# A change to a kernel

A Trainium2 kernel in raw Bass. Each change is traced through the code before it is run; then its result is given, and at the end why.

## The inputs

From the reference program:

~~~python
kernel_name = 'mk_gnn_resnorm_d4_gnn_r8_aa80c3'
~~~

The reference program's inputs, by name, type and shape:

~~~text
x: float32 [256, 768]
src: int32 [4352]
dst: int32 [4352]
edge_type_3: int32 [4352]
edge_type_34: int32 [4352]
L0_gnn_query_embs: float32 [8, 64, 768]
L0_gnn_W_rel1: float32 [3, 768, 768]
L0_gnn_W_root1: float32 [768, 768]
L0_gnn_b1: float32 [768]
L0_gnn_W_rel2: float32 [3, 768, 768]
L0_gnn_W_root2: float32 [768, 768]
L0_gnn_b2: float32 [768]
L0_gnn_Wg: float32 [768, 1536]
L0_gnn_bg: float32 [768]
L0_gnn_Wq: float32 [768, 1536]
L0_gnn_bq: float32 [768]
L1_gnn_W: float32 [768, 768]
L1_gnn_b: float32 [768]
L2_gnn_W1: float32 [3, 768, 768]
L2_gnn_q1: float32 [768, 4]
L2_gnn_k1: float32 [768, 4]
L2_gnn_b1: float32 [768]
L2_gnn_W2: float32 [3, 768, 768]
L2_gnn_q2: float32 [768, 1]
L2_gnn_k2: float32 [768, 1]
L2_gnn_b2: float32 [768]
L3_gnn_W_rel: float32 [34, 768, 768]
L3_gnn_W_root: float32 [768, 768]
L3_gnn_b_rgcn: float32 [768]
L3_gnn_W_gcn: float32 [768, 768]
L3_gnn_b_gcn: float32 [768]
~~~

## The kernel

This version passes the check below. Parts that the changes do not touch are left out, as marked.

~~~python
from contextlib import ExitStack
from itertools import product
import concourse.bass as bass
from concourse import mybir
P = 128
F32 = mybir.dt.float32
F32R = mybir.dt.float32r
BF16 = mybir.dt.bfloat16
I32 = mybir.dt.int32
ALU = mybir.AluOpType
ACT = mybir.ActivationFunctionType
AX = mybir.AxisListType
NODES, FEAT, EDGES = 256, 768, 4352
NT = NODES // P
KC = FEAT // P
EC = EDGES // P
HALF = FEAT // 2
# ... lines 18 to 33 left out
R3, R34 = 3, 34
HEADS1 = 4
SLOPE, MASKED = 0.2, 1e30
CAP = 2 * P
THIRD = FEAT // 3
# ... lines 39 to 42 left out
def build(nc, A):
    with ExitStack() as ctx:
        def sb(name, shape, dt=F32):
            return ctx.enter_context(nc.sbuf_tensor(name, shape, dt))
        def sem(name):
            return ctx.enter_context(nc.semaphore(name))
        PS = ctx.enter_context(nc.psum_tensor("PS", [P, 8, 512], F32))
        at_w = (nc.sbuf_base + 63) // 64 * 64
        W = [sb(f"W{i}", [P, KC, FEAT]) for i in range(2)]
        WR = [nc.alloc_sbuf_tensor_at(f"WR{i}", [P, KC, FEAT], F32R, offset=at_w + i * KC * FEAT * 4) for i in range(2)]
        xN, xT = sb("xN", [P, NT, FEAT]), sb("xT", [P, KC, NODES])
        xTR = nc.alloc_sbuf_tensor_at("xTR", [P, KC, NODES], F32R, offset=at_w + (2 * KC + NT) * FEAT * 4)
        at_h = (nc.sbuf_base + 63) // 64 * 64
# ... lines 56 to 62 stand in the diff
        ctx.enter_context(nc.sbuf_tensor("stretch", [P, 111 * 256], F32))
        def put(name, shape, dt, at):
            return nc.alloc_sbuf_tensor_at(name, shape, dt, offset=base + int(at * 1024))
        MT = [put(f"MT{i}", [P, KC, NODES], F32, 6 * i) for i in range(2)]
        CNT = put("CNT", [P, R3, NT, NODES], F32, 12)
        NRM = put("NRM", [P, R3, NT, NODES], F32, 18)
        arena = put("arena", [P, 14848], F32, 41)
        selmem = put("selmem", [P, 3072], F32, 99)
        ident, ones = sb("ident", [P, P]), sb("ones", [P, P])
        iota1, iotab = sb("iota1", [P, NODES]), sb("iotab", [P, NODES], BF16)
        relid = sb("relid", [P, R34])
        keys = sb("keys", [P, 4, EC], I32)
# ... lines 75 to 81 stand in the diff
        sd, rstd = sb("sd", [P, NT]), sb("rstd", [P, NT])
        eps = sb("eps", [P, 1])
        dinv = sb("dinv", [P, NT])
        nmax, first_exp = sb("nmax", [P, 8]), sb("first_exp", [P, 1])
        zsum, zinv = sb("zsum", [P, 8]), sb("zinv", [P, 8])
        def view(t, at, n, dt=F32):
            v = t[:, at:at + n]
            return v if dt == F32 else v.bitcast(dt)
        QH = [put(f"QH{h}", [P, UNITS, GATE_B, THIRD], F32R, 24 + 24 * h) for h in range(2)]
        SIGS, SIGP = (view(arena, 7936 + 1024 * i, 1024) for i in range(2))
        PRD = [view(arena, 9984 + 1024 * i, 1024) for i in range(2)] + [put(f"PRD{i}", [P, 1024], F32, 92 + 4 * i)[:] for i in (2, 3)]
        PRDP = [put(f"PRDP{i}", [P, 1024], F32, 4 * i)[:] for i in range(2)]
        QD = [view(arena, 12032 + 1024 * i, 1024) for i in range(2)]
        qiT, tanhT = put("qiT", [P, KC, NODES], F32, 100)[:], MT[0][:]
# ... lines 96 to 102 left out
        def query_sums(t, j, h):
            return tiles3(3 * t)[QLEN * j + HQ * h:QLEN * j + HQ * h + HQ]
        def node_rows(part, b):
            return QH[0][64 + BN * part:64 + BN * part + BN, :, b, :].rearrange("p (t q) f -> p t q f", t=NT)
        E = [put(f"E{i}", [P, EC, NODES], BF16, 72 + 17 * i)[:] for i in range(2)]
        WL = [[put(f"WL{x}{b}", [P, KC, 2, P], F32R, 72 + 12 * b + 6 * i) for b in range(2)] for i, x in enumerate(("hi", "lo"))]
        def third_turned(Wm, q):
# ... lines 110 to 115 stand in the diff
        WT = [[put(f"WT{x}{b}", [P, KC, THIRD], F32R, 12 + 12 * b + 6 * i) for b in range(2)] for i, x in enumerate(("hi", "lo"))]
        PT = [view(arena, 12288 + 768 * i, 768).rearrange("p (c n) -> p c n", c=R3 * NT) for i in range(2)]
        SEL = put("SEL", [P, QUADS, P], F32R, 96)
        RED = view(selmem, 11 * 256, 256).rearrange("p (i m) -> p i m", i=QUADS)
        CN = view(selmem, 0, 1536).rearrange("p (t c) -> p t c", t=NT)
        NM = view(selmem, 1536, 1536).rearrange("p (t c) -> p t c", t=NT)
        OH = view(arena, 7936, 1156).rearrange("p (r c) -> p r c", r=R34)
        RUN = view(arena, 9092, 1156)
        KEEP = view(arena, 10248, 1156)
        OHB = view(arena, 11404, 578, BF16).rearrange("p (r c) -> p r c", r=R34)
        PRES, INCL, SLOT1 = (hN[0:R34, 0, 256 * i:256 * i + 256] for i in range(3))
        SLOTB = hN[0:R34, 1, 0:128].bitcast(BF16)
        WS = [[put(f"W{x}{q}", [P, KC, HALF], F32R, 41 + 18 * q + 9 * i) for q in range(3)] for i, x in enumerate(("hi", "lo"))]
        MS = [[put(f"M{x}{b}", [P, KC, NODES], F32R, (95 if b else 0) + 6 * i) for b in range(2)] for i, x in enumerate(("hi", "lo"))]
        XS = [nc.alloc_sbuf_tensor_at(f"X{x}", [P, NT, FEAT], F32R, offset=at_h + 6144 * i) for i, x in enumerate(("hi", "lo"))]
        BB = put("BB", [P, NT * NODES], F32R, 12)
        CT = [put(f"CT{j}", [P, NODES], F32R, 14 + j) for j in range(2)]
        YS = [[put(f"Y{x}{b}", [P, HALF], F32R, 16 + 3 * b + 1.5 * i) for b in range(2)] for i, x in enumerate(("hi", "lo"))]
        OS = [put(f"OS{j}", [P, 2, NODES], BF16, 22 + j) for j in range(2)]
        OT = [put(f"OT{j}", [P, 2, P], BF16, 107 + 0.5 * j) for j in range(2)]
# ... lines 136 to 141 left out
        KS = sb("KS", [P, 2 * R34, 2])
        t34f = sb("t34f", [P, 3, EC])
        offs = sb("offs", [P, R34])
        UT = sb("UT", [P, P])
        pidx1, onesb = sb("pidx1", [P, 1]), sb("onesb", [P, 1], BF16)
        bad, flag = sb("bad", [P, 2]), sb("flag", [P, 1], I32)
        rcs, rcm = sb("rcs", [P, 2, 2]), sb("rcm", [P, 2])
# ... lines 149 to 153 left out
        keys_in, x_in, bg_in, small_in, out_done = (sem(n) for n in ("keys_in", "x_in", "bg_in", "small_in", "out_done"))
# ... lines 155 to 182 left out
        cn_turned, cn_copied, cn_ready = sem("cn_turned"), sem("cn_copied"), sem("cn_ready")
        rows_done, xT_dve, hT_act, hT_dve, evicted = (sem(n) for n in ("rows_done", "xT_dve", "hT_act", "hT_dve", "evicted"))
        wl_hi, wl_ready, wl_used = sem("wl_hi"), sem("wl_ready"), sem("wl_used")
        hs_hi, hs_ready, mt_hi = sem("hs_hi"), sem("hs_ready"), sem("mt_hi")
        wt_hi, wt_ready, wt_used, ts_ready = sem("wt_hi"), sem("wt_ready"), sem("wt_used"), sem("ts_ready")
        xr_copied, xr_turned, xrT_copied = sem("xr_copied"), sem("xr_turned"), sem("xrT_copied")
        qk_done, qk_copied, qkn_done, qkn_copied = sem("qk_done"), sem("qk_copied"), sem("qkn_done"), sem("qkn_copied")
# ... lines 190 to 198 stand in the diff
                             "flag_ready"))
        tab_out, slots_in, rel_in, relt_ready = (sem(n) for n in ("tab_out", "slots_in", "rel_in", "relt_ready"))
        rows_looked, slot_found, place_ready, sort_done = (sem(n) for n in ("rows_looked", "slot_found", "place_ready", "sort_done"))
        xs_hi, xs_ready, oh_ready, b_done, bb_ready, c_done, rc_max, rc_ready = (
            sem(n) for n in ("xs_hi", "xs_ready", "oh_ready", "b_done", "bb_ready", "c_done", "rc_max", "rc_ready"))
        msum_done, ms_hi, ms_ready, w_hi, w_lo, y_done, y_hi, y_ready, scat_done, ct_ready = (
            sem(n) for n in ("msum_done", "ms_hi", "ms_ready", "w_hi", "w_lo", "y_done", "y_hi", "y_ready", "scat_done", "ct_ready"))
        turned = lambda a: a.rearrange("(t p) n -> p t n", t=KC)
        WgT, WqT = A["WgT"], A["WqT"]
        gate_w = [WgT[0:FEAT], WqT[0:FEAT], WqT[FEAT:]]
        stream = [WgT[FEAT:], A["W_root1"]] + [A["W_rel1"][r] for r in range(R3)] + gate_w
        stream += [A["W_root2"]] + [A["W_rel2"][r] for r in range(R3)] + gate_w
        stream += [A["L1_W"]] + [A["W1"][r] for r in range(R3)] + [A["W2"][r] for r in range(R3)] + [A["L3_root"]]
# ... lines 212 to 215 left out
        def _(sp):
            for i, n in enumerate(("src", "dst", "t3", "t34")):
                sp.dma_start(keys[:, i, :], A[n].rearrange("(p c) -> p c", c=EC)).then_inc(keys_in, 16)
            def queries(g, u, h):
                for j in range(4):
                    sp.dma_start(QD[h][HQ * j:HQ * j + HQ, :], A["qU"][u, HQ * h:HQ * h + HQ]).then_inc(qd_in[h], 16)
            for m, w in enumerate(stream):
# ... lines 223 to 237 left out
                if m < 2:
                    sp.dma_start(qT[m][:], turned(A["qT"])[:, :, m * NODES:(m + 1) * NODES]).then_inc(q_in[m], 16)
# ... lines 240 to 244 left out
                if m == 0:
                    for q in range(3):
                        cols = slice(q * THIRD, (q + 1) * THIRD)
                        sp.dma_start(W[0][:, :, cols], turned(w)[:, :, cols]).then_inc(w_in[0] if q == 2 else first_in[q], 16)
                else:
                    sp.dma_start(W[m % 2][:], turned(w)).then_inc(w_in[m % 2], 16)
            for n in range(2 * R34):
# ... lines 252 to 258 left out
                sp.dma_start(W[(FIRST34 + r) % 2][:, :, cols], turned(A["L3_rel"][r])[:, :, cols]).then_inc(rel_w_in[r % 2][q], 16)
            m = FIRST34 + R34
            sp.wait_ge(w_lo, 2 * R34 - 2)
            sp.dma_start(W[m % 2][:], turned(A["L3_gcn"])).then_inc(w_in[m % 2], 16)
            for t in range(NT):
                sp.wait_ge(ln_done, 2 * 3 + t + 1)
                sp.dma_start(A["out"][t * P:(t + 1) * P, :], xN[:, t, :]).then_inc(out_done, 16)
            sp.wait_ge(out_done, 16 * NT)
        @block.gpsimd
        def _(pool):
            steps = [0]
            def then(ins):
                steps[0] += 1
                ins.then_inc(pool_step, 1)
                pool.wait_ge(pool_step, steps[0])
# ... lines 274 to 276 left out
            pool.dma_start(biasN[:, 5, :], A["bg"].partition_broadcast(P)).then_inc(bg_in, 16)
# ... lines 278 to 294 left out
            pool.dma_start(xN[:], A["x"].rearrange("(t p) f -> p t f", p=P)).then_inc(x_in, 16)
            pool.dma_start(xT[:], turned(A["xT"])).then_inc(x_in, 16)
            def third_lo_first(w):
                part = third_turned(WR[(1 + w // 3) % 2], w % 3)
                pool.wait_ge(wr_hi, w + 1)
                nc.gpsimd.tensor_tensor(part, third_turned(W[(1 + w // 3) % 2], w % 3), WH[(w + 1) % 3][:].bitcast(F32),
                                        ALU.subtract).then_inc(wr_ready, 1)
            third_lo_first(0)
            third_lo_first(1)
            pool.wait_ge(cnt_summed, R3)
            pool.dma_start(RELT[:], A["t34"].partition_broadcast(R34)).then_inc(rel_in, 16)
# ... lines 306 to 313 stand in the diff
            pool.dma_start(slot_tabb.rearrange("(r n) -> r n", r=R34), SLOTB).then_inc(tab_out, 16)
            for w in range(9, 12):
                third_lo_first(w)
            pool.wait_ge(wr_used, 3 * (R3 + 1))
            for i, n in enumerate(("b_gcn", "L1_b", "L2_b1", "L2_b2", "b_rgcn")):
                pool.dma_start(biasN[:, i, :], A[n].partition_broadcast(P)).then_inc(small_in, 16)
            for g in range(2):
                pool.wait_ge(hg_ready, GATE_B * (g + 1))
                pool.dma_start(QH[1][64:P], QH[0][64:P]).then_inc(hg_copied, 16)
                for c in range(2, STEPS, 4):
                    u, h, k = c // UB, c // QUADS % 2, by_pool(c)
                    if c % QUADS == 2:
                        pool.wait_ge(qd_in[h], 64 * (g * UNITS + u + 1))
                    pool.wait_ge(attn_done, g * STEPS + c + 1)
# ... lines 328 to 333 stand in the diff
        @block.tensor
        def _(pe):
            def weights(m):
                pe.wait_ge(w_in[m % 2], 16 * (m // 2 + 1))
            def keep_busy(count, bank):
                for _ in range(count):
                    pe.matmul(PS[:, bank, 0:NODES], iotab[:, 0:P], iotab[:], start=True, stop=True)
            def natural(bank, T, Wm, first=True, last=True, ready=None, tile_sem=None):
                for t in range(NT):
                    if t and tile_sem:
                        mm.then_inc(tile_sem, 1)
                    for h in range(2):
                        for k in range(KC):
                            if ready and t == h == 0 and k % 2 == 0:
                                ready(k // 2)
                            mm = pe.matmul(PS[:, bank + 2 * t + h, 0:HALF], T[:, k, t * P:(t + 1) * P],
                                           Wm[:, k, h * HALF:(h + 1) * HALF],
                                           start=first and k == 0, stop=last and k == KC - 1, skip_group_check=not first)
                return mm
            def turned_product(bank, T, Wm, first=True, last=True, between=None, ready=None, bank_sem=None):
                for m in range(KC):
                    if between and m:
                        between(m - 1)
                    for k in range(KC):
                        if ready and m == 0 and k % 2 == 0:
                            ready(k // 2)
                        mm = pe.matmul(PS[:, bank + m // 2, (m % 2) * NODES:(m % 2 + 1) * NODES], Wm[:, k, m * P:(m + 1) * P],
                                       T[:, k, :], start=first and k == 0 and m % 2 == 0,
                                       stop=last and k == KC - 1 and m % 2 == 1, skip_group_check=True)
# ... lines 363 to 398 left out
            def natural3(T, Wm, bank=0, first=False, last=False, tiles=range(NT), thirds=range(3), ready=None):
                for t in tiles:
                    for q in thirds:
                        at = 3 * t + q
                        out = PS[:, bank + at // 2, (at % 2) * THIRD:(at % 2 + 1) * THIRD]
                        for k in range(KC):
                            if ready and at == 0 and k % 2 == 0:
                                ready(k // 2)
                            mm = pe.matmul(out, T[:, k, t * P:(t + 1) * P], Wm[:, k, q * THIRD:(q + 1) * THIRD],
                                           start=first and k == 0 and at % 2 == 0,
                                           stop=last and k == KC - 1 and at % 2 == 1, skip_group_check=True)
# ... lines 410 to 420 left out
            def turn_part(j):
                for t in range(NT):
                    for k in (2 * j, 2 * j + 1):
                        bank, at = (6 + t, k) if k < 4 else (5, 2 * t + k - 4)
                        mm = pe.transpose(PS[:, bank, at * P:(at + 1) * P], hT[:, k, t * P:(t + 1) * P], ident[:])
                return mm
            def to_turned(bank, N, ready=None):
                for t in range(NT):
                    if ready:
                        ready(t)
                    for k in range(KC):
# ... lines 432 to 436 left out
            for at in range(4 * 3):
                pe.matmul(PS[:, at // 2, (at % 2) * THIRD:(at % 2 + 1) * THIRD], ones[0:1, :],
                          biasN[0:1, 5, at % 3 * THIRD:(at % 3 + 1) * THIRD], start=at % 2 == 0, stop=False, skip_group_check=True)
# ... lines 440 to 462 left out
            def first_product(p):
                turn = 0
                T = (TS[0], xTR if p == 0 else TS[1])
                for q in range(3):
# ... lines 467 to 469 left out
                    for ks in ((0, 1, 2, 3), (4, 5)) if q == 0 else (range(KC),):
                        for c in range(2):
                            for k in ks:
# ... lines 473 to 477 left out
                                for a, b in ((0, 0), (1, 0), (0, 1)):
                                    mm = pe.matmul(PS[:, q, c * NODES:(c + 1) * NODES], Wq[b][:, k, c, :], T[a][:, k, :],
                                                   start=p == 0 and k == 0 and a == b == 0 and c == 0,
                                                   stop=p == R3 and k == KC - 1 and b == 1 and c == 1, skip_group_check=True)
# ... lines 482 to 487 left out
            def split_product(p, after_first=None):
                for q in range(3):
                    w = 3 * p + q
                    pe.wait_ge(wl_ready, w + 1)
                    for ks in ((0, 1, 2, 3), (4, 5)) if q == 0 else (range(KC),):
                        for c in range(2):
                            for k in ks:
# ... lines 495 to 499 left out
                                for a, b in ((0, 0), (1, 0), (0, 1)):
                                    mm = pe.matmul(PS[:, q, c * NODES:(c + 1) * NODES], WL[b][w % 2][:, k, c, :], TS[a][:, k, :],
                                                   start=p == 0 and k == 0 and a == b == 0 and c == 0,
                                                   stop=p == R3 and k == KC - 1 and b == 1 and c == 1, skip_group_check=True)
# ... lines 504 to 506 left out
            for g in range(2):
# ... lines 508 to 609 left out
                if g == 1:
                    keep_busy(18, 3)
# ... lines 612 to 620 left out
            for t in range(NT):
                for c in range(R3 * NT):
                    at = t * R3 * NT + c
                    mm = pe.transpose(PS[:, at // 4, (at % 4) * P:(at % 4 + 1) * P], CNT[:, c // NT, c % NT, t * P:(t + 1) * P], ident[:])
            mm.then_inc(cn_turned, 1)
            keep_busy(28, 3)
# ... lines 627 to 631 left out
            def gcn_aggregate(n):
                for s in range(NT):
                    pe.wait_ge(gcn_scaled, 2 * n - 1 + s)
                    for t in range(NT):
                        for h in range(2):
                            mm = pe.matmul(PS[:, 2 * t + h, 0:HALF], AI[:, s, t * P:(t + 1) * P],
                                           hN[:, s, h * HALF:(h + 1) * HALF], start=s == 0, stop=s == NT - 1)
                        if s == NT - 1:
# ... lines 640 to 664 stand in the diff
                for q in range(3):
                    w = 3 * n + q
                    pe.wait_ge(wt_ready, w + 1)
                    if n % R3 == 2 and q == 0:
                        pe.wait_ge(xr_copied, n - 1)
                    for t in range(NT):
                        at = 3 * t + q
                        for i, (k, (a, b)) in enumerate(product(range(KC), ((0, 0), (1, 0), (0, 1)))):
                            if n % R3 == 0 and at == 0 and i % 6 == 0:
                                pe.wait_ge(ts_ready, n + k // 2 + 1)
# ... lines 675 to 697 stand in the diff
                    for c in range(R3 * NT):
                        r, s = divmod(c, NT)
                        mm = pe.matmul(PS[:, 4 - h % 2 * 2 + c // 4, (c % 4) * P:(c % 4 + 1) * P],
                                       qkN[:, s, r, H + h:H + h + 1].to_broadcast([P, P]), ident[:], start=True, stop=True)
                    mm.then_inc(key_spread, 1)
                def turn_probs(u):
                    pe.wait_ge(p_ready, u + 1)
# ... lines 705 to 709 left out
                def weighted_sum(u):
# ... lines 711 to 714 left out
                    width = min(FEAT // H, HALF)
                    for part in range(FEAT // H // width):
                        at = h * (FEAT // H) + part * width
                        bank = u % 2 if l == 0 else 2 * t + part
                        for c in range(R3 * NT):
                            mm = pe.matmul(PS[:, bank, 0:width], PT[u % 2][:, c, :],
                                           XR[:, c // NT, c % NT, at:at + width], start=c == 0, stop=c == R3 * NT - 1)
                        mm.then_inc(att_sum, 1)
                for h in range(min(H, 2)):
                    spread_keys(h)
                keep_busy(30 if l == 0 else 52, 7)
                for i in range(2 * H):
                    turn_probs(u0 + i)
                    if i % 2 == 0 and i // 2 + 2 < H:
# ... lines 729 to 731 left out
                weighted_sum(u0 + 2 * H - 1)
                u0 += 2 * H
                if l == 0:
                    for t in range(NT):
                        if t:
                            keep_busy(18, 7)
                        pe.wait_ge(att_done, t + 1)
                        for k in range(KC):
# ... lines 740 to 742 left out
            keep_busy(18, 7)
# ... lines 744 to 777 left out
            def half_product(p, s):
# ... lines 779 to 784 left out
                for k in range(KC):
# ... lines 786 to 864 left out
        def _(act):
# ... lines 866 to 903 left out
            for g in range(2):
# ... lines 905 to 930 left out
                for j in range(3):
# ... lines 932 to 935 left out
                    for m in (2 * j, 2 * j + 1):
                        ins = nc.scalar.activation(hT[:, m, :], PS[:, j, (m % 2) * NODES:(m % 2 + 1) * NODES], ACT.Relu,
                                                   bias=biasT[:, g, m:m + 1])
                    ins.then_inc(relu_done, 1)
# ... lines 940 to 969 left out
                for j in range(3):
                    act.wait_ge(aq_summed, 3 * g + j + 1)
                    for m in (2 * j, 2 * j + 1):
                        ins = nc.scalar.activation(alphaT[:, m, :], hqT[:, m, :], ACT.Sigmoid, bias=biasT[:, 2, m:m + 1])
                    ins.then_inc(alpha_done, 1)
# ... lines 975 to 998 left out
            def third_hi(w):
# ... lines 1000 to 1003 left out
                if w >= 2:
                    act.wait_ge(wt_used, w - 1)
# ... lines 1006 to 1015 left out
            turned_hi(0)
            u0 = 0
            for l, H in enumerate((HEADS1, 1)):
                def rows_out(r):
                    act.wait_ge(wt_used, 3 * (l * R3 + r + 1))
                    nc.scalar.copy(XR[:, r].rearrange("p t f -> p (t f)"),
                                   PS[:, 3 * (r % 2):3 * (r % 2) + 3, :].rearrange("p b n -> p (b n)")).then_inc(xr_copied, 1)
# ... lines 1023 to 1030 stand in the diff
                        if w == 0:
# ... lines 1032 to 1038 stand in the diff
                    if u >= 2:
                        act.wait_ge(exp_done, u - 1)
                    for r in range(R3):
                        ins = nc.scalar.activation(SC[u % 2][:, r * NODES:(r + 1) * NODES],
                                                   PS[:, 4 - h % 2 * 2 + r // 2, (r % 2) * NODES:(r % 2 + 1) * NODES], ACT.Identity,
                                                   bias=qkN[:, t, r, h:h + 1])
                    ins.then_inc(score_done, 1)
                def turned_probs(u):
# ... lines 1047 to 1050 left out
                for u in range(u0, u0 + 2 * H):
                    if u + 1 < u0 + 2 * H:
# ... lines 1053 to 1059 left out
                turned_probs(u0 + 2 * H - 1)
                u0 += 2 * H
# ... lines 1062 to 1139 left out
        def _(dve):
            steps = [0]
            def then(ins):
                steps[0] += 1
                ins.then_inc(dve_step, 1)
                dve.wait_ge(dve_step, steps[0])
            V = nc.vector
            def onehot(out, key):
                for c in range(EC):
                    ins = V.tensor_scalar(out[:, c, :], iotab[:], key[:, c:c + 1], None, ALU.is_equal)
                return ins
# ... lines 1151 to 1153 left out
            then(V.tensor_scalar(keyf[:, 0:2, :], keyf[:, 0:2, :], 1.0, None, ALU.add))
            dve.wait_ge(consts, 1)
            then(V.scalar_tensor_tensor(out=ekey[:, 0, :], in0=keyf[:, 2, :], scalar=1.5, in1=keyf[:, 1, :], op0=ALU.is_lt, op1=ALU.mult))
            then(V.tensor_scalar(ekey[:, 1, :], keyf[:, 2, :], STEP - 1.0, 1.0, ALU.mult, ALU.add))
            for c in range(EC):
                V.tensor_scalar(S1[:, c, :], iotab[:], keyf[:, 0, c:c + 1], None, ALU.is_equal)
                V.tensor_scalar(E[1][:, c, :], iotab[:], ekey[:, 0, c:c + 1], ekey[:, 1, c:c + 1], ALU.is_equal, ALU.mult
                                ).then_inc(chunk_ready, 1)
            dve.wait_ge(chunk_ready, EC)
            for h in range(2):
# ... lines 1164 to 1166 left out
                then(V.tensor_scalar(NRM[:, 0], both, STEP / 4, 1.0 / STEP, ALU.subtract, ALU.mult))
                then(V.tensor_scalar(high, NRM[:, 0], ROUND, ROUND, ALU.add, ALU.subtract))
                then(V.scalar_tensor_tensor(out=low, in0=high, scalar=-STEP, in1=both, op0=ALU.mult, op1=ALU.add))
            V.tensor_tensor(CNT[:, 0], CNT[:, 0], NRM[:, 1], ALU.add).then_inc(cnt_copied, 1)
            V.tensor_tensor(CNT[:, 1], CNT[:, 1], NRM[:, 2], ALU.add).then_inc(cnt_copied, 1)
            then(V.scalar_tensor_tensor(out=ekey[:, 0, :], in0=keyf[:, 2, :], scalar=2.0, in1=keyf[:, 1, :], op0=ALU.is_equal, op1=ALU.mult))
            onehot(E[0], ekey[:, 0, :]).then_inc(e_ready, R3)
            onehot(E[1], keyf[:, 1, :]).then_inc(d1_ready, 1)
            def normalise_counts(n):
# ... lines 1176 to 1178 left out
                V.tensor_tensor(NRM[:, n], CNT[:, n], RC[:, 1, :].unsqueeze(1).to_broadcast([P, NT, NODES]), ALU.mult
# ... lines 1180 to 1202 left out
            V.tensor_tensor_scan(RUN, KEEP, OH.rearrange("p r c -> p (r c)"), 0.0, ALU.mult, ALU.add).then_inc(run_ready, 1)
            normalise_counts(2)
            then(V.tensor_tensor(AI[:], CNT[:, 0], CNT[:, 1], ALU.add))
            then(V.tensor_tensor(AI[:], AI[:], CNT[:, 2], ALU.add))
            dve.wait_ge(consts, 2)
            for s in range(NT):
                ins = V.tensor_tensor(AI[:, s, s * P:(s + 1) * P], AI[:, s, s * P:(s + 1) * P], ident[:], ALU.add)
            ins.then_inc(ai_ready, 1)
# ... lines 1211 to 1216 left out
            then(V.tensor_tensor(RV, RV, offs[:].unsqueeze(2).to_broadcast([P, R34, EC]), ALU.add))
            then(V.tensor_tensor(RV, RV, OH, ALU.mult))
            then(V.tensor_reduce(t34f[:, 0, :], RV.rearrange("p r c -> p c r"), AX.X, ALU.add))
            sums_lo_first(1)
            then(V.tensor_scalar(t34f[:, 1, :], t34f[:, 0, :], float(P), 1.0, ALU.is_gt, ALU.add))
            then(V.tensor_scalar(t34f[:, 0, :], t34f[:, 0, :], float(P), None, ALU.add))
            then(V.scalar_tensor_tensor(out=t34f[:, 0, :], in0=t34f[:, 1, :], scalar=float(-P), in1=t34f[:, 0, :],
                                        op0=ALU.mult, op1=ALU.add))
            then(V.scalar_tensor_tensor(out=t34f[:, 1, :], in0=rel, scalar=2.0, in1=t34f[:, 1, :], op0=ALU.mult, op1=ALU.add))
            dve.wait_ge(c34_done, 1)
            C34 = PS[0:R34, 5, NODES:2 * NODES]
            V.tensor_reduce(bad[0:R34, 1:2], C34, AX.X, ALU.add)
            then(V.tensor_scalar(PRES, C34, 0.5, None, ALU.is_gt))
            then(V.tensor_tensor_scan(INCL, ones[0:R34, 0:1].to_broadcast([R34, NODES]), PRES, 0.0, ALU.mult, ALU.add))
            then(V.tensor_tensor(SLOT1, INCL, PRES, ALU.mult))
            V.tensor_copy(SLOTB, SLOT1).then_inc(slots_ready, 1)
            then(V.tensor_scalar(bad[0:R34, 0:1], INCL[:, NODES - 1:NODES], float(P), None, ALU.is_gt))
            V.scalar_tensor_tensor(out=bad[0:R34, 0:1], in0=bad[0:R34, 1:2], scalar=float(CAP), in1=bad[0:R34, 0:1],
                                   op0=ALU.is_gt, op1=ALU.add).then_inc(bad_ready, 1)
            dve.wait_ge(rel_in, 16)
            V.tensor_scalar(RELT[:], RELT[:], 1.0, pidx1[0:R34, 0:1], ALU.add, ALU.is_equal).then_inc(relt_ready, 1)
# ... lines 1238 to 1246 left out
            for c in range(EC):
                if c % 2 == 0:
                    dve.wait_ge(rows_looked, c // 2 + 1)
                V.tensor_tensor_reduce(E[1][:, c, :], PS[:, 3 + c // 2 % 3, (c % 2) * NODES:(c % 2 + 1) * NODES], E[1][:, c, :],
                                       1.0, 0.0, ALU.mult, ALU.add, t34f[:, 2, c:c + 1]).then_inc(slot_found, 1)
            dve.wait_ge(slot_found, EC)
            V.tensor_tensor(PVAL[:, :, :, 0], PCOL[:], keyf[:, 0, :].unsqueeze(2).to_broadcast([P, EC, COLS34]), ALU.mult)
            V.tensor_tensor(PVAL[:, :, :, 1], PCOL[:], t34f[:, 2, :].unsqueeze(2).to_broadcast([P, EC, COLS34]), ALU.mult
                            ).then_inc(place_ready, 1)
            sv = SEL[:].rearrange("p i (j l) -> p (i j) l", j=4)
            for i in range(4):
                rows = slice(32 * i, 32 * i + 32)
                V.tensor_copy(sv[rows], ident[rows, rows].unsqueeze(1 if i < 2 else 2).to_broadcast([32, BN, HQ])
# ... lines 1260 to 1267 left out
            for g in range(2):
# ... lines 1269 to 1280 left out
                for c in range(STEPS):
# ... lines 1282 to 1291 left out
                    V.tensor_tensor(PRD[k % 4], sig, QD[h], ALU.mult).then_inc(prod_done, 1)
# ... lines 1293 to 1305 left out
                for j in range(3):
# ... lines 1307 to 1311 left out
                    V.tensor_tensor(hqT[:, ks], PS[:, 3 + j, :].rearrange("p (k n) -> p k n", k=2), hqT[:, ks], ALU.add
                                    ).then_inc(aq_summed, 1)
                    dve.wait_ge(alpha_done, 3 * g + j + 1)
                    then(V.tensor_tensor(tanhT[:, ks], tanhT[:, ks], alphaT[:, ks], ALU.mult))
                    V.tensor_tensor(hT[:, ks, :], hT[:, ks, :], tanhT[:, ks], ALU.add).then_inc(gate_part, 1)
# ... lines 1317 to 1320 left out
                if g == 0:
# ... lines 1322 to 1325 left out
                    V.tensor_copy(hN[:, :, 512:FEAT], rest).then_inc(hN_ready, 1)
                else:
                    dve.wait_ge(part_turned, 3)
                    for t in range(NT):
                        then(V.tensor_tensor(xN[:, t, 0:512], PS[:, 6 + t, :], xN[:, t, 0:512], ALU.add))
                        V.bn_stats(stats[:, t, 0, :], xN[:, t, 0:HALF])
                    dve.wait_ge(part_turned, 4)
                    then(V.tensor_tensor(xN[:, :, 512:FEAT], rest, xN[:, :, 512:FEAT], ALU.add))
                    for t in range(NT):
                        ins = V.bn_stats(stats[:, t, 1, :], xN[:, t, HALF:FEAT])
                    then(ins)
# ... lines 1337 to 1348 left out
            def row_stats(t):
                for h in range(2):
                    ins = V.bn_stats(stats[:, t, h, :], xN[:, t, h * HALF:(h + 1) * HALF])
                then(ins)
            def normalise(n):
                for t in range(NT):
                    ins = V.bn_aggr(mv[:, t, :], stats[:, t, :, :])
                ins.then_inc(var_ready, 1)
                dve.wait_ge(sd_ready, n)
                then(V.reciprocal(rstd[:], sd[:]))
                for t in range(NT):
                    V.tensor_scalar(xN[:, t, :], xN[:, t, :], mv[:, t, 0:1], rstd[:, t:t + 1], ALU.subtract, ALU.mult).then_inc(ln_done, 1)
                dve.wait_ge(ln_done, 2 * n)
            def gcn_out(n, bias):
                then(V.tensor_tensor(xN[:], xN[:], biasN[:, bias, :].unsqueeze(1).to_broadcast([P, NT, FEAT]), ALU.add))
                for t in range(NT):
                    dve.wait_ge(gcn_sum, 2 * n - 1 + t)
                    xv = xN[:, t, :].rearrange("p (h f) -> p h f", h=2)
                    then(V.scalar_tensor_tensor(out=xv, in0=PS[:, 2 * t:2 * t + 2, 0:HALF], scalar=dinv[:, t:t + 1], in1=xv,
                                                op0=ALU.mult, op1=ALU.add))
# ... lines 1369 to 1371 left out
            dve.wait_ge(small_in, SMALL)
# ... lines 1373 to 1389 left out
                                    TS[0][:, 2 * i:2 * i + 2, :].bitcast(F32), ALU.subtract).then_inc(ts_ready, 1)
            third_lo(0)
            rows_lo_turned(0)
            third_lo(1)
            dve.wait_ge(cn_copied, 1)
            V.tensor_scalar(NM, CN, 0.5, MASKED, ALU.is_lt, ALU.mult).then_inc(cn_ready, 1)
            dve.wait_ge(cn_ready, 1)
# ... lines 1397 to 1402 stand in the diff
                    if isinstance(x, int):
                        if 9 * l + x < 18:
# ... lines 1405 to 1422 stand in the diff
                    then(V.scalar_tensor_tensor(out=SC[u % 2], in0=SC[u % 2], scalar=SLOPE, in1=SC[u % 2],
                                                op0=ALU.mult, op1=ALU.min))
                    V.tensor_tensor_reduce(SC[u % 2], NM[:, (u - u0) % NT, :], SC[u % 2], 1.0, 3e38, ALU.add, ALU.min,
                                           nmax[:, c:c + 1]).then_inc(max_ready, 1)
                def head_out(u):
                    h, t = divmod(u, NT)
                    cols = slice(h * (FEAT // H), (h + 1) * (FEAT // H))
                    dve.wait_ge(att_sum, u + 1)
                    V.scalar_tensor_tensor(out=hN[:, t, cols], in0=PS[:, u % 2, 0:FEAT // H], scalar=zinv[:, u:u + 1],
                                           in1=biasN[:, bias, cols], op0=ALU.mult, op1=ALU.add).then_inc(evicted, 1)
                def elu(t):
                    flat = lambda a: a.rearrange("p a b -> p (a b)")
                    dve.wait_ge(evicted, 2 * H - 1 + t)
                    V.tensor_scalar(flat(MT[0][:, 3 * t:3 * t + 3, :]), hN[:, t, :], 0.0, None, ALU.min).then_inc(elu_min, 1)
                    then(V.tensor_scalar(hN[:, t, :], hN[:, t, :], 0.0, -1.0, ALU.max, ALU.add))
                    dve.wait_ge(elu_exp, t + 1)
                    V.tensor_tensor(hN[:, t, :], hN[:, t, :], flat(xT[:, 3 * t:3 * t + 3, :]), ALU.add).then_inc(att_done, 1)
                row_max(u0)
# ... lines 1441 to 1454 stand in the diff
                    head_out(2 * H - 1)
                    elu(1)
                else:
                    for t in range(NT):
                        for part in range(2):
                            dve.wait_ge(att_sum, u0 + 2 * t + part + 1)
                            xv = xN[:, t, part * HALF:(part + 1) * HALF]
                            then(V.scalar_tensor_tensor(out=xv, in0=PS[:, 2 * t + part, 0:HALF], scalar=zinv[:, t:t + 1], in1=xv,
                                                        op0=ALU.mult, op1=ALU.add))
                            ins = V.bn_stats(stats[:, t, part, :], xv)
                    then(ins)
                u0 += 2 * H
# ... lines 1467 to 1476 left out
            def pair_onehots(p, j):
                if p and j == 0:
                    dve.wait_ge(c_done, p)
                for e in range(2):
                    key = KS[:, 4 * p + 2 * j + e, :]
                    V.tensor_scalar(OS[j][:, e, :], iotab[:], key[:, 0:1], None, ALU.is_equal)
                    ins = V.tensor_scalar(OT[j][:, e, :], iotab[:, 0:P], key[:, 1:2], None, ALU.is_equal)
                if j == 1:
                    ins.then_inc(oh_ready, 1)
# ... lines 1486 to 1499 left out
            def rows_lo(w):
                p, s = divmod(w, 4)
                dve.wait_ge(y_hi, w + 1)
                V.scalar_tensor_tensor(out=YS[1][s % 2][:], in0=PS[:, 4 + s % 2, 0:HALF], scalar=rcs[:, p % 2, s // 2:s // 2 + 1],
                                       in1=YS[0][s % 2][:].bitcast(F32), op0=ALU.mult, op1=ALU.subtract).then_inc(y_ready, 1)
            def keys34(r, buf):
                return V.scalar_tensor_tensor(out=ekey[:, buf, :], in0=keyf[:, 3, :], scalar=relid[:, r], in1=keyf[:, 1, :],
                                              op0=ALU.is_equal, op1=ALU.mult)
# ... lines 1508 to 1512 left out
            def normalise34(r, j):
# ... lines 1514 to 1519 left out
                V.tensor_tensor(N34[j], A34[j], RC[:, 1, :].unsqueeze(1).to_broadcast([P, NT, NODES]), ALU.mult).then_inc(nrm_ready, 1)
# ... lines 1521 to 1563 left out
            for t in range(NT):
                V.tensor_tensor(hN[:, t, :].rearrange("p (h f) -> p h f", h=2), PS[:, 2 * t:2 * t + 2, 0:HALF],
                                biasN[:, 4, :].rearrange("p (h f) -> p h f", h=2), ALU.add).then_inc(h1_copied, 1)
# ... lines 1567 to 1570 left out
_IN = {
# ... lines 1572 to 1577 left out
    "W1": ("L2_gnn_W1", None), "qk1": (("L2_gnn_q1", "L2_gnn_k1"), "cols"), "L2_b1": ("L2_gnn_b1", None),
    "W2": ("L2_gnn_W2", None), "qk2": (("L2_gnn_q2", "L2_gnn_k2"), "cols"), "L2_b2": ("L2_gnn_b2", None),
# ... lines 1580 to 1582 left out
def kernel(**inputs):
# ... lines 1584 to 1588 left out
    for name, (source, layout) in _IN.items():
# ... lines 1590 to 1593 left out
        if layout in ("rows", "rowsT"):
# ... lines 1595 to 1602 left out
    handles["out"] = nc.dram_tensor("out", (NODES, FEAT), F32, kind="ExternalOutput").ap()
# ... lines 1604 to 1606 left out
~~~

## The check

Each version is built for the chip and then run in the instruction-level simulator with its race detector on. The run must end, and the outputs must be finite and agree with the reference within bounds. A version can fail by a data race, a semaphore race, a deadlock, NaN or inf, wrong values, a read of memory that it has not written, or a refusal by the build. The simulator fills memory that was never written with NaN and refuses most reads of bytes that still belong to an earlier tile.

## Change 1, to the kernel above

~~~diff
--- before.py
+++ after.py
@@ -56,7 +56,7 @@
         hN, hT = sb("hN", [P, NT, FEAT]), sb("hT", [P, KC, NODES])
         biasN = sb("biasN", [P, 6, FEAT])
         S1 = nc.alloc_sbuf_tensor_at("S1", [P, EC, NODES], BF16, offset=at_h)
-        SMALL = 16 * 7
+        SMALL = 16 * 6
         WH = [nc.alloc_sbuf_tensor_at(f"WH{i}", [P, KC, 2, P], F32R, offset=at_h + 1024 * (12 + 6 * i)) for i in range(3)]
         AI = sb("AI", [P, NT, NODES])
         base = (nc.sbuf_base + 63) // 64 * 64
@@ -75,7 +75,7 @@
         keyf = sb("keyf", [P, 4, EC])
         ekey = sb("ekey", [P, 2, EC])
         biasT = sb("biasT", [P, 3, KC])
-        qk1, qk2 = sb("qk1", [P, KC, 2 * HEADS1]), sb("qk2", [P, KC, 2])
+        qk1 = sb("qk1", [P, KC, 2 * HEADS1])
         qkN = sb("qkN", [P, NT, R3, 2 * HEADS1])
         RC = sb("RC", [P, 2, NODES])
         stats, mv = sb("stats", [P, NT, 2, 6]), sb("mv", [P, NT, 2])
@@ -110,6 +110,9 @@
             return Wm[:].rearrange("p k (c f) -> p k c f", c=KC)[:, :, 2 * q:2 * q + 2, :]
         XR = view(arena, 0, 4608).rearrange("p (r t f) -> p r t f", r=R3, t=NT)
         XT = view(arena, 4608, 4608).rearrange("p (r k n) -> p r k n", r=R3, k=KC)
+        QKB = view(arena, 4608, 2 * FEAT)
+        QKC = QKB.rearrange("p (f c) -> p c f", c=2)
+        SEEN = [view(arena, 6144 + FEAT * i, FEAT) for i in range(4)]
         SC = [view(arena, 9216 + 768 * i, 768) for i in range(2)]
         EX = [view(arena, 10752 + 768 * i, 768) for i in range(2)]
         TS = [put(f"T{x}", [P, KC, NODES], F32R, 6 * i) for i, x in enumerate(("hi", "lo"))]
@@ -190,9 +193,10 @@
         key_spread, score_done, max_ready, exp_done = sem("key_spread"), sem("score_done"), sem("max_ready"), sem("exp_done")
         p_ready, p_turned, pt_copied, att_sum, att_done = (sem(n) for n in ("p_ready", "p_turned", "pt_copied", "att_sum", "att_done"))
         elu_min, elu_exp = sem("elu_min"), sem("elu_exp")
+        qkb_in, row_half, qk_made = sem("qkb_in"), sem("row_half"), sem("qk_made")
         ts_hi, xrT_act = sem("ts_hi"), sem("xrT_act")
-        def dve_turned(l, j):
-            return 8 * l + (j + 1 if j < 7 else j)
+        def dve_turned(j):
+            return j + 1 if j < 7 else j
         enc_done, h1_copied, rel_done = sem("enc_done"), sem("h1_copied"), sem("rel_done")
         run_ready, offs_done, d1_ready, c34_done, slots_ready, bad_ready, bad_summed, flag_ready = (
             sem(n) for n in ("run_ready", "offs_done", "d1_ready", "c34_done", "slots_ready", "bad_ready", "bad_summed",
@@ -306,8 +310,7 @@
             third_lo_first(2)
             for i, n in enumerate(("b1", "b2", "bq")):
                 pool.dma_start(biasT[:, i, :], A[n].rearrange("(t p) -> p t", t=KC), allow_slow_non_contiguous=True).then_inc(relu_bias_in, 16)
-            for t, n in ((qk1, "qk1"), (qk2, "qk2")):
-                pool.dma_start(t[:], turned(A[n])).then_inc(small_in, 16)
+            pool.dma_start(qk1[:], turned(A["qk1"])).then_inc(small_in, 16)
             for w in range(3, 9):
                 third_lo_first(w)
             pool.wait_ge(slots_ready, 1)
@@ -328,6 +331,8 @@
                     if k >= 2:
                         pool.wait_ge(red_done, g * STEPS + c - 7)
                     nc.gpsimd.tensor_tensor(PRDP[k % 2], SIGP, QD[h], ALU.mult).then_inc(pool_prod, 1)
+            pool.wait_ge(qk_done, 1)
+            pool.dma_start(QKB, A["qk2"].rearrange("f c -> (f c)").partition_broadcast(P)).then_inc(qkb_in, 16)
             pool.wait_ge(tab_out, 16)
             pool.wait_ge(wt_used, 3 * 2 * R3)
             pool.dma_start(SLB[:], slot_tabb.partition_broadcast(P)).then_inc(slots_in, 16)
@@ -640,25 +645,25 @@
                             mm.then_inc(gcn_sum, 1)
             gcn_aggregate(1)
             keep_busy(26, 7)
-            def turn_rows(l, r):
-                pe.wait_ge(xr_copied, R3 * l + r + 1)
+            def turn_rows(r):
+                pe.wait_ge(xr_copied, r + 1)
                 for j in range(3 * r, 3 * r + 3):
                     if j >= 2:
-                        pe.wait_ge(xrT_copied, dve_turned(l, j - 2))
+                        pe.wait_ge(xrT_copied, dve_turned(j - 2))
                     for kk in range(2):
                         k = (2 * j + kk) % KC
                         for t in range(NT):
                             mm = pe.transpose(PS[:, 6 + j % 2, kk * NODES + t * P:kk * NODES + (t + 1) * P], XR[:, r, t, k * P:(k + 1) * P],
                                               ident[:])
                     mm.then_inc(xr_turned, 1)
-            def queries_keys(l, r, H, qk):
-                pe.wait_ge(xrT_copied, dve_turned(l, 3 * r + 2))
+            def queries_keys(r):
+                pe.wait_ge(xrT_copied, dve_turned(3 * r + 2))
                 if r == R3 - 1:
-                    pe.wait_ge(xrT_act, l + 1)
+                    pe.wait_ge(xrT_act, 1)
                 for t in range(NT):
-                    at = (t * R3 + r) * 2 * H
+                    at = (t * R3 + r) * 2 * HEADS1
                     for k in range(KC):
-                        mm = pe.matmul(PS[:, 3, at:at + 2 * H], XT[:, r, k, t * P:(t + 1) * P], qk[:, k, :],
+                        mm = pe.matmul(PS[:, 3, at:at + 2 * HEADS1], XT[:, r, k, t * P:(t + 1) * P], qk1[:, k, :],
                                        start=k == 0, stop=k == KC - 1)
                 return mm
             def rows(n, bank, after_second=None):
@@ -675,23 +680,32 @@
                             mm = pe.matmul(PS[:, bank + at // 2, (at % 2) * THIRD:(at % 2 + 1) * THIRD],
                                            TS[a][:, k, t * P:(t + 1) * P], WT[b][w % 2][:, k, :],
                                            start=i == 0 and at in (0, 3, 4), stop=i == 3 * KC - 1 and q == 2, skip_group_check=True)
+                        if n == 2 * R3 - 1 and at == 2:
+                            mm.then_inc(row_half, 1)
                     mm.then_inc(wt_used, 1)
                     if q == 1 and after_second:
                         after_second()
             to_turned(0, xN, ready=lambda t: pe.wait_ge(ln_done, 2 + t + 1)).then_inc(x_turned, 1)
             u0 = 0
-            for l, (H, qk) in enumerate(((HEADS1, qk1), (1, qk2))):
+            for l, H in enumerate((HEADS1, 1)):
                 keep_busy(11, 3 if l == 0 else 7)
                 rows(R3 * l, 0)
                 rows(R3 * l + 1, 3)
-                turn_rows(l, 0)
-                rows(R3 * l + 2, 0, after_second=lambda: turn_rows(l, 1))
-                pe.wait_ge(small_in, SMALL)
-                queries_keys(l, 0, H, qk)
-                queries_keys(l, 1, H, qk)
-                turn_rows(l, 2)
-                queries_keys(l, 2, H, qk).then_inc(qk_done, 1)
-                pe.wait_ge(qkn_copied, l + 1)
+                if l == 0:
+                    turn_rows(0)
+                    rows(2, 0, after_second=lambda: turn_rows(1))
+                    pe.wait_ge(small_in, SMALL)
+                    queries_keys(0)
+                    queries_keys(1)
+                    turn_rows(2)
+                    queries_keys(2).then_inc(qk_done, 1)
+                else:
+                    rows(R3 + 2, 0)
+                    keep_busy(18, 7)
+                if l == 0:
+                    pe.wait_ge(qkn_copied, 1)
+                else:
+                    pe.wait_ge(qk_made, 2 * R3 * NT)
                 def spread_keys(h):
                     if h >= 2:
                         pe.wait_ge(score_done, u0 + 2 * h - 2)
@@ -1023,8 +1037,11 @@
                 for r in range(R3):
                     for w in range(9 * l + 3 * r, 9 * l + 3 * r + 3):
                         if w == 9 * l + 8:
+                            if l == 1:
+                                act.wait_ge(qk_made, 2 * R3 * NT)
                             rows_out(2)
-                            act.wait_ge(xr_turned, 9 * l + 8)
+                        if w == 8:
+                            act.wait_ge(xr_turned, 8)
                             nc.scalar.copy(XT[:, 2, 2:4, :], PS[:, 7, :].rearrange("p (k n) -> p k n", k=2)).then_inc(xrT_act, 1)
                         if w + 2 < 18:
                             third_hi(w + 2)
@@ -1032,7 +1049,10 @@
                             nc.scalar.activation(first_exp[:], eps[:], ACT.Exp)
                     if r < R3 - 1:
                         rows_out(r)
-                act.wait_ge(qkn_copied, l + 1)
+                if l == 0:
+                    act.wait_ge(qkn_copied, 1)
+                else:
+                    act.wait_ge(qk_made, 2 * R3 * NT)
                 def scores(u):
                     h, t = divmod(u - u0, NT)
                     act.wait_ge(key_spread, u0 // 2 + h + 1)
@@ -1397,6 +1417,8 @@
             u0 = 0
             for l, (H, bias) in enumerate(((HEADS1, 2), (1, 3))):
                 if l == 1:
+                    dve.wait_ge(qkb_in, 16)
+                    then(V.tensor_scalar(QKB, QKB, -1.0, None, ALU.mult))
                     rows_lo_turned(1)
                 order = [2, 3, 4, 5, 6, "r0", 7, 8, "r1", 9, "r2", 10]
                 for x in order:
@@ -1405,18 +1427,36 @@
                             third_lo(9 * l + x)
                         continue
                     r = int(x[1])
-                    for j in range(3 * r, 3 * r + 3):
+                    for j in range(3 * r, 3 * r + 3) if l == 0 else ():
                         if j == 7:
                             continue
                         k = 2 * j % KC
-                        dve.wait_ge(xr_turned, l * 9 + j + 1)
+                        dve.wait_ge(xr_turned, j + 1)
                         V.tensor_copy(XT[:, r, k:k + 2, :], PS[:, 6 + j % 2, :].rearrange("p (k n) -> p k n", k=2)
                                       ).then_inc(xrT_copied, 1)
+                    if l == 1:
+                        for t in range(NT):
+                            if r < R3 - 1:
+                                dve.wait_ge(xr_copied, R3 + r + 1)
+                                row = XR[:, r, t, :]
+                            else:
+                                if t == 0:
+                                    dve.wait_ge(row_half, 1)
+                                else:
+                                    dve.wait_ge(wt_used, 3 * 2 * R3)
+                                row = PS[:, 0:3, :].rearrange("p b n -> p (b n)")[:, t * FEAT:(t + 1) * FEAT]
+                            for c in range(2):
+                                n = 4 * r + 2 * t + c
+                                if n >= 4:
+                                    dve.wait_ge(qk_made, n - 3)
+                                V.tensor_tensor_reduce(SEEN[n % 4], row, QKC[:, c, :], 1.0, 0.0, ALU.mult, ALU.add,
+                                                       qkN[:, t, r, c:c + 1]).then_inc(qk_made, 1)
                     if r == 1 and l == 1:
                         then(V.tensor_tensor(xN[:], xN[:], biasN[:, bias, :].unsqueeze(1).to_broadcast([P, NT, FEAT]), ALU.add))
-                dve.wait_ge(qk_done, l + 1)
-                V.tensor_scalar(qkN[:, :, :, 0:2 * H], PS[:, 3, 0:NT * R3 * 2 * H].rearrange("p (t r h) -> p t r h", t=NT, r=R3),
-                                -1.0, None, ALU.mult).then_inc(qkn_copied, 1)
+                if l == 0:
+                    dve.wait_ge(qk_done, 1)
+                    V.tensor_scalar(qkN[:], PS[:, 3, 0:NT * R3 * 2 * H].rearrange("p (t r h) -> p t r h", t=NT, r=R3),
+                                    -1.0, None, ALU.mult).then_inc(qkn_copied, 1)
                 def row_max(u):
                     c = u % 8
                     dve.wait_ge(score_done, u + 1)
@@ -1441,14 +1481,14 @@
                 for u in range(u0, u0 + 2 * H):
                     if u + 1 < u0 + 2 * H:
                         row_max(u + 1)
-                    if l == 0 and u >= 2:
-                        head_out(u - 2)
                     dve.wait_ge(exp_done, u + 1)
                     c = u % 8
                     V.tensor_tensor_reduce(EX[u % 2], EX[u % 2], CN[:, (u - u0) % NT, :], 1.0, 1e-16, ALU.mult, ALU.add,
                                            zsum[:, c:c + 1]).then_inc(p_ready, 1)
                     dve.wait_ge(p_ready, u + 1)
                     then(V.reciprocal(zinv[:, c:c + 1], zsum[:, c:c + 1]))
+                    if l == 0 and u >= 2:
+                        head_out(u - 2)
                 if l == 0:
                     head_out(2 * H - 2)
                     elu(0)
~~~

### Trace

1. Hunks in diff order.
- `SMALL` goes from 16*7 to 16*6. The SBUF tensor `qk2` is dropped.
- Views `QKB` (arena floats 4608..6144), `QKC` (stride-2 view of it) and `SEEN[0..3]` (6144..9216) are new.
- Semaphores `qkb_in`, `row_half`, `qk_made` are new. `dve_turned` loses `l`.
- Pool: the `qk2` load is dropped. After the gate loop come a wait on `qk_done` and a broadcast DMA into `QKB`.
- PE: `turn_rows` and `queries_keys` run for layer 0 only. `row_half` rises in `rows(5, 0)`. In layer 1 `keep_busy(18, 7)` and a wait for `qk_made` 12 replace the rest.
- ACT: `rows_out(2)` in layer 1 waits for `qk_made` 12. The XT copy runs only at w == 8.
- DVE: layer 1 negates `QKB` and forms `qkN` with 12 `tensor_tensor_reduce`; `qkN` from bank 3 is layer 0 only. `head_out(u - 2)` moves behind the reciprocal.

2. `SMALL`. Increments on `small_in`: five biases plus one `qk1` load, 6*16 = 96. Both printed waits ask for the full sum, so no partial count is relied on.

3. Arena. `XT` was 4608..9216; `QKB` plus 4*768 ends at 9216 exactly, and `SC` starts at 9216. `XR` ends at 4608. In KiB from `base` the views are 59..77. Could the DMA overwrite a live `XT`? Pool waits `qk_done` 1, put on the last matmul of `queries_keys(2)` in layer 0. MATMULs complete in program order by the Trainium skill's TensorE page, so all XT reads are over. XT's writers are covered too: PE waited `xrT_copied` 3, 6, 8 (`dve_turned(2)`, `(5)`, `(8)`) and `xrT_act` 1. Layer 1 no longer writes XT: the DVE loop runs over `()` and the ACT copy is under `if w == 8`. Closed.

4. A later owner of 59..77 KiB: `WS` spans 41..95. Their writers are in left-out lines. ACT and PE both wait for `qk_made` 12 before layer-1 attention, and DVE's own attention work follows it, so what depends on that attention is behind the last `SEEN` write and `QKB` read. `SLB` has a left-out address, but its load still waits `wt_used` 18.

5. `QKB` contents. `turned(A["qk2"])` filled [P, KC, 2], so the source is (768, 2). Flattened it has 1536 elements, interleaved f, c. `QKC = QKB.rearrange("p (f c) -> p c f", c=2)` picks column c at stride 2: c 0 is the query, c 1 the key. DVE reads only after `dve.wait_ge(qkb_in, 16)`, the full count of that one DMA, and the negation is under `then`, which waits. The old -1.0 factor is thus kept.

6. Layer-1 reduce. n = 4r + 2t + c runs 0..11. Trip n = 0: `XR[:, 0, 0, :]` after `xr_copied` 4, writes `SEEN[0]` and `qkN[:, 0, 0, 0:1]`. Trip n = 4: waits `qk_made` 1, reuses `SEEN[0]`. Last, n = 11: waits 8, reuses `SEEN[3]`. Total 12 = `2 * R3 * NT`. `SEEN` first writes follow DVE's own wait on `qk_done` 1. The operands have 768 elements each, all from partition 0; for r = 2 only one tensor input is PSUM, as the VectorE limit demands. The call form matches the printed `E[1]` lookup.

7. `qkN` reuse. Are layer-0 reads over? ACT's `scores` finish before `score_done` 8, which DVE's `row_max` waits; PE's `spread_keys` precedes `key_spread`, which ACT waits before its scores. New readers: index h = 0 as ACT bias, index H + h = 1 in `spread_keys`, both after `qk_made` 12. Closed.

8. PSUM in `rows(5, 0)`. Order over q then t: at 0 (bank 0), 3 (bank 1), 1 (bank 0), 4 (bank 2), 2 (bank 1), 5 (bank 2). `row_half` sits on the last matmul of at 2. Row t = 0 is columns 0..767: bank 0 and the low half of bank 1. PE then still writes at 5, bank 2 only, so it cannot collide with DVE by bank × quadrant. Row t = 1 (bank 1 high, bank 2) waits `wt_used` 18, on at 5. `keep_busy(18, 7)` uses bank 7, which layer-0 and the opening `keep_busy(11, ... 7)` use as well. No instruction gets two increments: `row_half` is on at 2, `wt_used` on at 5.

9. ACT against DVE in banks 0..2: `act.wait_ge(qk_made, 2 * R3 * NT)` comes before `rows_out(2)`, so reads do not coincide. `rows_out(1)` reads banks 3..5. Closed.

10. Removed waits. `turn_rows(1, 2)` gave PE `xr_copied` 6. Does `weighted_sum` in layer 1 now read `XR[:, 2]`, or write banks 0..3, before `rows_out(2)` ends? PE's `turn_probs` waits `p_ready`, which DVE raises after `exp_done`, which ACT raises after the scores, issued behind `rows_out(2)`. The PSUM page states that ScalarE's queue is strict FIFO; the printed code also signals only the last of several activations. So the chain orders it. `spread_keys(0)` writes banks 4 and 5, read by `rows_out(1)`: DVE waited `xr_copied` 5 before `qk_made` 12. Closed.

11. Deadlock in layer 1. DVE order: third_lo 11..15, r0, 16, 17, r1, r2. r0 needs `rows_out(0)`, after `wt_used` 12 and `third_hi(13)`; PE's w = 9..11 need only thirds already made. `third_hi(14..16)` follow `rows_out(0)`, so third_lo 14, 15 are served without r0. `rows_out(1)` needs `wt_used` 15, whose w = 12..14 are ready; `third_hi(17)` comes behind it at w = 15. third_lo 16 and 17 precede r1, so PE finishes w = 15..17 and raises `row_half` and `wt_used` 18 without waiting for r2. ACT stops at w = 17 only for `qk_made` 12, after all `third_hi`. No cycle. Pool reaches the `QKB` load after its gate loop, needing only layer 0's `qk_done`.

12. Moved `head_out`. At trip u it waits `att_sum` u - 1, so PE must have done `weighted_sum(u - 2)`. The lines between `turn_probs` and that call are partly left out; the tail call `weighted_sum(u0 + 2 * H - 1)` shows a one-trip lag. `weighted_sum(u - 2)` then follows `turn_probs(u - 1)`, needing `p_ready` u, given one trip earlier. Bank u % 2 is reused by `weighted_sum(u)`, which up to u = 6 follows `p_ready` u + 2, in the next DVE trip, behind this eviction; for the tail call at u = 7 that does not serve, and its wait is in the left-out lines. `zinv` column u - 2 was written two trips before. Loop covers heads 0..5, tail 6 and 7. Closed but for the left-out lines.

13. Names: `dve_turned` is called with one argument at both printed sites. `qk2` as an SBUF name has no printed use left; three semaphores are added, and the total cannot be formed from the printed lines.

14. Nothing found fails. The riskiest new access is DVE's PSUM read of row t = 0 beside PE's last third; `mm.then_inc(row_half, 1)` at at == 2, with at 5 confined to bank 2, closes it. The forecast is a pass, with residual doubt in left-out waits around `weighted_sum` and `WS`.

Verdict before the run: it passes the check (chance of passing: 86 in 100).

### Result

The version passed the check. It also gave the right result on a Trainium2 chip.

## Why change 1 passed

A near version failed with a data race:

~~~text
RaceCondition: Single-core race (core 0)
WRITE(arena_60) without proper synchronization with prior op WRITE(arena_60) which is DVE instruction #623, but this WRITE is only synchronized with DVE instructions through #621.
Prior Instruction I-11053 : DVE TENSOR_TENSOR_REDUCE wait:S[xr_copied]>=4 out=[dt.float32@arena_60_set+6144:[[14848, 128], [1, 768]], dt.float32@qkN_set:[[48, 128], [1, 1]]] in=[dt.float32@arena_60_set:[[14848, 128], [1, 768]], dt.float32@arena_60_set+4608:[[14848, 128], [2, 768]], 0, 1] isa_opcode=174 verify=True op_name=TENSOR_TENSOR_REDUCE rd1_en=True subdim=0 shape=CustomDveShape.TTSS imm2=0.0 row=1 perf_max=0 stateful=False 
[cut]
~~~

From that version to this one (the hunks that bear on the fault; 3 others are left out):

~~~diff
--- before.py
+++ after.py
@@ -113,5 +113,5 @@
         QKB = view(arena, 4608, 2 * FEAT)
         QKC = QKB.rearrange("p (f c) -> p c f", c=2)
-        SEEN = [view(arena, 6144 + FEAT * i, FEAT) for i in range(2)]
+        SEEN = [view(arena, 6144 + FEAT * i, FEAT) for i in range(4)]
         SC = [view(arena, 9216 + 768 * i, 768) for i in range(2)]
         EX = [view(arena, 10752 + 768 * i, 768) for i in range(2)]
@@ -194,5 +194,5 @@
         p_ready, p_turned, pt_copied, att_sum, att_done = (sem(n) for n in ("p_ready", "p_turned", "pt_copied", "att_sum", "att_done"))
         elu_min, elu_exp = sem("elu_min"), sem("elu_exp")
-        qkb_in, row_half = sem("qkb_in"), sem("row_half")
+        qkb_in, row_half, qk_made = sem("qkb_in"), sem("row_half"), sem("qk_made")
         ts_hi, xrT_act = sem("ts_hi"), sem("xrT_act")
         def dve_turned(j):
@@ -1439,13 +1447,15 @@
                                 row = PS[:, 0:3, :].rearrange("p b n -> p (b n)")[:, t * FEAT:(t + 1) * FEAT]
                             for c in range(2):
-                                ins = V.tensor_tensor_reduce(SEEN[c], row, QKC[:, c, :], 1.0, 0.0, ALU.mult, ALU.add,
-                                                             qkN[:, t, r, c:c + 1])
+                                n = 4 * r + 2 * t + c
+                                if n >= 4:
+                                    dve.wait_ge(qk_made, n - 3)
+                                V.tensor_tensor_reduce(SEEN[n % 4], row, QKC[:, c, :], 1.0, 0.0, ALU.mult, ALU.add,
+                                                       qkN[:, t, r, c:c + 1]).then_inc(qk_made, 1)
                     if r == 1 and l == 1:
                         then(V.tensor_tensor(xN[:], xN[:], biasN[:, bias, :].unsqueeze(1).to_broadcast([P, NT, FEAT]), ALU.add))
                 if l == 0:
                     dve.wait_ge(qk_done, 1)
-                    ins = V.tensor_scalar(qkN[:], PS[:, 3, 0:NT * R3 * 2 * H].rearrange("p (t r h) -> p t r h", t=NT, r=R3),
-                                          -1.0, None, ALU.mult)
-                ins.then_inc(qkn_copied, 1)
+                    V.tensor_scalar(qkN[:], PS[:, 3, 0:NT * R3 * 2 * H].rearrange("p (t r h) -> p t r h", t=NT, r=R3),
+                                    -1.0, None, ALU.mult).then_inc(qkn_copied, 1)
                 def row_max(u):
                     c = u % 8
~~~

The place most easily broken is the scratch output of the twelve layer-1 `tensor_tensor_reduce` instructions. Each writes a 768-float product into `SEEN`, which nothing reads, so no data dependency orders two writes to one slot, and they follow each other on DVE without `then`.

Two lines keep it right: `SEEN[n % 4]`, and `dve.wait_ge(qk_made, n - 3)` for n >= 4. The write of trip n reuses the slot of trip n - 4, whose increment is number n - 3; only these DVE instructions raise `qk_made`, so that wait covers exactly the earlier writer.

The near version had two slots, wrote `SEEN[c]` and had no wait on an earlier reduce between trips; only the last `ins` carried an increment. Its message names a prior reduce that waits `xr_copied` >= 4 and writes `arena_60_set+6144` from row `arena_60_set`: r = 0, t = 0, c = 0, slot `SEEN[0]`. The later writer is cut off; likely it is r = 0, t = 1, c = 0, the next user of that slot. It is DVE instruction #623 that was unordered, with synchronisation only through #621.

The rule comes from the message: two DVE writes to the same bytes need a wait or an explicit drain between them, queue order alone being refused. The VectorE page warns similarly, for a read after a write, that DRAIN does not make it safe.

The trace in hindsight. The forecast was right. Step 6 decided it: slot reuse at n = 4 waits for 1, at n = 11 for 8, total 12, all correct on recount. It closes the near version's hazard, though the last step ranked the PSUM row split as riskier. That split holds too: t = 0 fills bank 0 and half of bank 1, and at 5 writes only bank 2.

Step 12 rested on left-out lines, guessing the lag of `weighted_sum` from its tail call; step 4 left the `WS` writers open. The clean run settles both doubts, and the `SLB` address, for the simulator; the right result on the chip shows no harm there.

To carry over. When reduces are added back to back on VectorE, check their unused full-size output as well as the accumulator: each reuse of a scratch slot needs a wait that covers the earlier writer, or an explicit drain.
